# A change to a kernel

A Trainium2 kernel in raw Bass. Each change is traced through the code before it is run; then its result is given, and at the end why.

## The inputs

The reference program's inputs, by name, type and shape:

~~~text
x: float32 [1250, 768]
src: int32 [41250]
dst: int32 [41250]
L0_gnn_Wsrc: float32 [2, 768, 768]
L0_gnn_bsrc: float32 [2, 768]
L0_gnn_Wdst: float32 [2, 768, 768]
L0_gnn_bdst: float32 [2, 768]
L0_gnn_attn: float32 [2, 8, 96]
L0_gnn_ln_w: float32 [2, 768]
L0_gnn_ln_b: float32 [2, 768]
L0_gnn_on_w: float32 [768]
L0_gnn_on_b: float32 [768]
L0_mix_W_qkv: float32 [768, 2304]
L0_mix_b_qkv: float32 [2304]
L0_mix_W_out: float32 [768, 768]
L0_mix_b_out: float32 [768]
L0_ffn_in_weight: float32 [384, 768]
L0_ffn_in_bias: float32 [384]
L0_ffn_out_weight: float32 [384, 768]
~~~

## The kernel

This version passes the check below. Parts that the changes do not touch are left out, as marked.

~~~python
from contextlib import ExitStack, contextmanager
import concourse.bass as bass
from concourse import mybir
F32, BF16, I32 = mybir.dt.float32, mybir.dt.bfloat16, mybir.dt.int32
ALU, ACT, AX = mybir.AluOpType, mybir.ActivationFunctionType, mybir.AxisListType
P = 128
N, D, E = 1250, 768, 41250
LAYERS, H = 2, 8
HD = D // H
NT = -(-N // P)
FULL = N // P
LAST = N - FULL * P
KC = D // P
HALF = D // 2
HK = P // H
HW = HD + 1
QUAD = 4
HX = HD + QUAD
TX = H * HX
HM = 4
HH = H // HM
G = 4
ME = G * P
TILE_BITS = 7
UNROLL = 4
S = 32
QS = P // S
QS_BITS = 2
NS = NT * QS
TILES = (E + NS * (P - 1)) // P
NM = -(-TILES // G)
COLS = -(-NM * G // P)
# ... lines 33 to 35 left out
SP_ROWS = SPLIT * S
# ... lines 37 to 51 left out
    def __init__(self, engine, sem, at=0):
        self.engine, self.sem, self.at = engine, sem, at
# ... lines 54 to 57 left out
def allocator(nc, ctx):
    def sb(name, shape, dtype=F32):
        return ctx.enter_context(nc.sbuf_tensor(name, shape, dtype))
    return sb
@contextmanager
def signals(nc, names):
    with ExitStack() as ctx:
        sems = [ctx.enter_context(nc.semaphore(name)) for name in names]
        yield sems
        with nc.Block() as block:
            @block.sync
            def _(sp):
                for s in sems:
                    sp.sem_clear(s)
def kept_signals(nc, ctx, worn, names):
    sems = [ctx.enter_context(nc.semaphore(name)) for name in names]
    worn.extend(sems)
    return sems
# ... lines 76 to 80 left out
class Norm:
    SIGNALS = ["stats_done", "order", "applied"]
    def __init__(self, sb, name, sems, count=NT):
# ... lines 84 to 90 left out
        self.stats_done, self.order, self.applied = sems
# ... lines 92 to 102 left out
    def scales(self, step):
# ... lines 104 to 114 left out
        step(dve.tensor_scalar(self.work[:].bitcast(I32), self.var[:].bitcast(I32), 1, None, ALU.arith_shift_right))
        step(dve.tensor_scalar(self.rstd[:].bitcast(I32), self.work[:].bitcast(I32), -1.0, ROOT_SEED, ALU.mult, ALU.add))
# ... lines 117 to 135 left out
def sort_edges(src, dst, nc, iota_p, src_pad, dst_pad, unsorted, src_raw, dst_raw, **_):
    C = RAW // ME
    with nc.If(nc.values_load(unsorted[0:1, 0:1], min_val=0, max_val=E) > 0):
        with ExitStack() as ctx:
            sb = allocator(nc, ctx)
            fill = sb("so_fill", [1, RAW - E], I32)
            zeros = sb("so_zeros", [1, RAW - E], I32)
            node = sb("so_node", [P, NT])
            row_i, row, junk = sb("so_row_i", [P, ME], I32), sb("so_row", [P, ME]), sb("so_junk", [P, ME])
# ... lines 145 to 147 left out
            place = sb("so_place", [P, G], I32)
            ends = [sb(f"so_ends{k}", [P, G], I32) for k in range(2)]
# ... lines 150 to 155 left out
            with nc.Block() as block:
# ... lines 157 to 191 left out
                def _(act):
                    with act.Fori(0, C) as c:
                        act.wait_ge(placed, c + 1)
                        act.wait_ge(place_seen, c + 1)
                        act.activation(place[:], ps[:], ACT.Copy).then_inc(place_ready, 1)
# ... lines 197 to 233 left out
                            step(dve.tensor_copy(part[:, t:t + 1], upto[:, t, ME - 1:ME]))
                            step(dve.tensor_tensor(below[:, t:t + 1], below[:, t:t + 1], part[:, t:t + 1], ALU.add))
                        dve.sem_inc(ready, 1)
                        dve.wait_ge(placed, c + 1)
def stretches():
    out = []
    for j in range(G):
        at = j * NM
        while at < (j + 1) * NM:
            n = min((j + 1) * NM, (at // P + 1) * P) - at
            out.append((j, at - j * NM, at // P, at % P, n))
            at += n
    return out
# ... lines 247 to 252 stand in the diff
        iota_p=sb("iota_p", [P, 1]),
        node_of=sb("node_of", [P, 1]),
        split_of=sb("split_of", [P, 1]),
        iota_row=sb("iota_row", [P, P]),
        nodes=sb("nodes", [P, NT, D]),
        head_mask=sb("head_mask", [P, H]),
        head_rows=sb("head_rows", [P, P]),
        quarter_mask=sb("quarter_mask", [P, 2, G * HH]),
# ... lines 261 to 268 stand in the diff
        src_raw=dram("src_raw", [RAW], I32),
        dst_raw=dram("dst_raw", [RAW], I32),
        src_pad=dram("src_pad", [E + ME], I32),
        dst_pad=dram("dst_pad", [E + ME], I32),
        local_rows=dram("local_rows", [NM, G, P], BF16),
        run_flags=dram("run_flags", [NM, G, 2 * P], BF16),
        global_rows=dram("global_rows", [2 + SLOTS * P]),
        block_list=dram("block_list", [SLOTS], I32),
        table=dram("table", [NT * P, TX]),
        x_mix=dram("x_mix", [P, NT * D]),
    )
def by_head(ap):
    return ap.rearrange("p (g h r) -> p h g r", h=H, r=QUAD)
BANKS = 4
SCANS = 4
ADDS = 2 * G
EXPS = 1 + G
TAIL = 3
JOINED, ALONE = ((0, 1), (2, 3)), (4, 5)
LOOPS = (NM - TAIL) // UNROLL
assert LOOPS * UNROLL + TAIL == NM
def landed(layer, b, rounds):
    return 16 * G * (layer * len(range(b, NM, UNROLL)) + rounds)
def places_of(nc, engine, places, m, macros, count=NS):
    return nc.values_load_multi_w_load_instructions(places[0:1, bass.ds(m * G, macros * G)], engines=(engine,), min_val=0, max_val=count - 1,
                                                    skip_runtime_bounds_check_because="a count of the blocks before the last one, or a spare one")[1]
def macro(i, k):
# ... lines 296 to 302 stand in the diff
    def __init__(self, nc, sb):
        self.room = sb("ah_room", [P, 2 * G * TX])
        self.w_src, self.w_loaded = self.room[:, 0:KC * D].rearrange("p (c n) -> p c n", c=KC), nc.alloc_semaphore("ah_w_loaded")
        self.rows = [self.room[:, b * G * TX:(b + 1) * G * TX].rearrange("p (j x) -> p j x", j=G) for b in range(2)]
        self.place = [sb(f"ah_place{b}", [SP_ROWS, ME], BF16) for b in range(2)]
        self.index = [sb(f"ah_index{b}", [P, G], I32) for b in range(UNROLL)]
        self.attn_rows, self.attn_size, self.attn_sign = sb("ah_attn_rows", [KC, P]), sb("ah_attn_size", [P, KC]), sb("ah_attn_sign", [P, KC])
        self.cont_b, self.ends = sb("ah_cont_b", [P, 1], BF16), sb("ah_ends", [P, 2])
        self.pair_sign, self.sign_mask = sb("ah_pair_sign", [P, KC]), sb("ah_sign_mask", [P, KC, H])
def attend(layer, ahead, sums, table, local_rows, run_flags, src_index, dst_local, first_dst, still_first, block_of, sum_of,
           iota_row, split_of, ident, head_rows, quarter_mask, dst_rows, sems, nc, **_):
    with ExitStack() as ctx:
        def sb(name, shape, dtype=F32):
            return ctx.enter_context(nc.sbuf_tensor(f"{name}_{layer}", shape, dtype))
        def psum(name):
            return ctx.enter_context(nc.psum_tensor(f"{name}_{layer}", [P, BANK], F32))
        rows = [*ahead.rows, *(sb(f"at_rows{b}", [P, G, TX])[:] for b in range(2, UNROLL))]
        index, attn_size, pair_sign, sign_mask = ahead.index, ahead.attn_size, ahead.pair_sign, ahead.sign_mask
        place = [*ahead.place, *(sb(f"at_place{b}", [SP_ROWS, ME], BF16) for b in range(2, UNROLL))]
        relu = [sb(f"at_relu{c}", [P, ME]) for c in range(KC)]
        flags = [sb(f"at_flags{b}", [P, 2, P], BF16) for b in range(UNROLL)]
        left = [sb(f"at_left{b}", [P, P]) for b in range(2)]
        right, shifted = sb("at_right", [P, P]), sb("at_shifted", [P, P])
        rise, drop, first_max = sb("at_rise", [P, 1]), sb("at_drop", [P, G * HH]), sb("at_first_max", [P, 1])
# ... lines 327 to 332 stand in the diff
        gap, merge = sb("at_gap", [P, 2, G * HH]), sb("at_merge", [P, G, 2, HH])
        scaled = [[spread[:].rearrange("p j h d -> p (j h d)")[:, (j * HH + k) * HW:(j * HH + k + 1) * HW] for k in range(HH)] for j in range(G - 1)]
        turned = [psum(f"at_turned{c}") for c in range(BANKS)]
        heads = psum("at_heads")
# ... lines 337 to 343 stand in the diff
            return (b * KC + c) % BANKS
        def head_row(j):
            return heads[j * S:j * S + H, 0:P]
        def part(j):
            return total[j // 2][:, j % 2 * HH * HX:(j % 2 + 1) * HH * HX].rearrange("p (k d) -> p k d", k=HH)
        with nc.Block() as block:
            @block.sync
            def _(sp):
                def load_local(m, b):
                    sp.dma_start(place[b][:], local_rows[bass.ds(m, 1)].rearrange("o j e -> o (j e)").broadcast_to([SP_ROWS, ME])).then_inc(local_loaded[b], 16)
                def load_flags(m, b):
                    sp.dma_start(flags[b][:].rearrange("p k e -> p (k e)"),
                                 run_flags[bass.ds(m, 1)].rearrange("o j f -> (o j) f").unsqueeze(1).broadcast_to([G, S, 2 * P])).then_inc(flags_loaded[b], 16)
                def reload(m, b):
                    sp.wait_ge(turned_done, m * KC + KC)
                    load_local(m + UNROLL, b)
                    sp.wait_ge(scanned, m * SCANS + (SCANS + 2))
# ... lines 361 to 368 left out
                for m in range((LOOPS - 1) * UNROLL, NM - UNROLL):
                    reload(m, m % UNROLL)
            @block.gpsimd
            def _(pool):
                def gather(m, b, paced=True):
                    pool.wait_ge(index_ready, m + 1)
                    for j in range(G):
                        if paced and j == 1:
                            pool.wait_ge(scanned, (m - 3) * SCANS + 2 * SCANS)
                        if paced and j == 2:
                            pool.wait_ge(spread_ready, m - 2)
                        if paced and j == 3:
                            pool.wait_ge(totalled, (m - 3) * 2 + 1)
                        pool.sem_inc(index_seen, 1)
                        pool.indirect_dma_start(rows[b][:, j, :], None, table,
# ... lines 384 to 389 left out
                for m in range(LOOPS * UNROLL, NM):
                    gather(m, m % UNROLL)
                for b in range(UNROLL):
                    pool.wait_ge(gathered[b], landed(layer, b, len(range(b, NM, UNROLL))))
            @block.scalar
            def _(act):
                def bend(m, b, c, first=False):
                    if not first:
                        act.wait_ge(heads_done, m)
                    act.wait_ge(turned_done, m * KC + (c + 1))
                    act.activation(relu[c][:], turned[chunk(b, c)][:], ACT.Relu, scale=attn_size[:, c:c + 1]).then_inc(bent, 1)
                def drops(m, b):
                    act.wait_ge(scanned, m * SCANS + (SCANS + 2))
                    act.activation(rise[:], left[(b + 1) % 2][:, P - 1:P], ACT.Identity, bias=right[:, 0:1], scale=-1.0).then_inc(raised, 1)
                    act.wait_ge(raised, m + 2)
                    act.activation(drop[:], quarter_mask[:, 0], ACT.Relu, scale=rise[:]).then_inc(dropped, 1)
                def weights(m):
# ... lines 407 to 412 stand in the diff
                        act.activation(factor[b % 2][:, j, :], heads[:, P + j * HH:P + (j + 1) * HH], ACT.Exp,
                                       scale=first_dst[:, bass.ds(m * G + j, 1)]).then_inc(weights_ready, 1)
                def slot(turn, head, first=False, fresh=False):
                    if turn:
                        bend(turn[0], turn[1], 0, first)
                        bend(turn[0], turn[1], 1, first)
                    if head:
                        drops(head[0], head[1])
                        weights(head[0])
# ... lines 422 to 432 stand in the diff
                with act.Fori(0, LOOPS) as i:
                    for b in range(UNROLL):
                        slot(macro(i, b + 2), macro(i, b + 1))
                slot(macro(LOOPS, 2), macro(LOOPS, 1))
                slot(None, macro(LOOPS, 2))
                act.wait_ge(merged, 1)
                for j in range(1, G):
                    act.activation(merge[:, j], back[:, 0:2 * G * HH].rearrange("p (s j k) -> p j s k", s=2, j=G)[:, j], ACT.Exp,
                                   scale=first_dst[:, j:j + 1]).then_inc(merge_seen, 1)
            @block.tensor
            def _(pe):
                def turn_chunk(m, b, round, at, c):
                    if c == 0:
                        pe.wait_ge(gathered[b], landed(layer, b, round + 1))
                        pe.wait_ge(place_ready, m + 1)
                    pe.wait_ge(bent, m * KC + (c + 1))
                    for j in range(G):
                        into = turned[chunk(b, c)][:, j * P:(j + 1) * P]
                        pe.matmul(into, dst_rows[:, bass.ds(at[j], 1), c * P:(c + 1) * P].rearrange("p o d -> p (o d)"),
                                  place[b][:, j * P:(j + 1) * P], start=True, stop=False)
# ... lines 453 to 463 stand in the diff
                            pe.matmul(head_row(j), sign_mask[:, c, :], relu[c][:, j * P:(j + 1) * P], start=False, stop=False)
                    for k, (_, c) in enumerate(JOINED):
                        pe.wait_ge(joined, m * len(JOINED) + (k + 1))
                        for j in range(G):
                            last = pe.matmul(head_row(j), sign_mask[:, c, :], relu[c][:, j * P:(j + 1) * P], start=False, stop=c == JOINED[-1][1])
                    last.then_inc(heads_done, 1)
                def turn_back(m):
                    pe.wait_ge(weights_ready, m * EXPS + EXPS)
                    pe.wait_ge(scanned, m * SCANS + (SCANS + 3))
                    pe.transpose(back[:, 0:P], shifted[:], ident[:]).then_inc(turned_back, 1)
                def sum_drops(m):
                    pe.wait_ge(dropped, m + 1)
                    pe.matmul(heads[:, P:P + G * HH], head_rows[:], drop[:], start=True, stop=True).then_inc(turned_back, 1)
                def messages(m, b, pair):
                    if pair == 0:
                        pe.wait_ge(spread_ready, m + 1)
                    pe.wait_ge(added, m * ADDS + (pair + 1) * ADDS // 2)
                    for j in (2 * pair, 2 * pair + 1):
                        for h in range(H):
                            last = pe.matmul(part(j)[h % HM * S:(h % HM + 1) * S, h // HM, :], spread[:, j, h, :],
                                             rows[b][:, j, :].rearrange("p (g h r) -> p h g r", h=H, r=QUAD)[:, h], start=True, stop=True)
                    last.then_inc(totalled, 1)
                def slot(turn, head, message):
                    if turn:
                        at = places_of(nc, mybir.EngineType.PE, block_of, turn[0], 1)
                    if message:
                        for pair in range(2):
                            messages(message[0], message[1], pair)
                    if head:
                        sum_heads(head[0], head[1])
                    if turn:
                        for c in range(3):
                            turn_chunk(*turn, at, c)
                    if head:
                        turn_back(head[0])
                    if turn:
                        for c in range(3, 5):
                            turn_chunk(*turn, at, c)
                    if head:
# ... lines 503 to 508 stand in the diff
                slot(macro(0, 1), macro(0, 0), None)
                with pe.Fori(0, LOOPS) as i:
                    for b in range(UNROLL):
                        slot(macro(i, b + 2), macro(i, b + 1), macro(i, b))
                slot(macro(LOOPS, 2), macro(LOOPS, 1), macro(LOOPS, 0))
                slot(None, macro(LOOPS, 2), macro(LOOPS, 1))
                slot(None, None, macro(LOOPS, 2))
                pe.wait_ge(merge_ready, 1)
                pe.matmul(back[:, 0:2 * G * HH], head_rows[:], gap[:].rearrange("p s k -> p (s k)"), start=True, stop=True).then_inc(merged, 1)
            @block.vector
            def _(dve):
                def build_place(m, b, round):
                    dve.wait_ge(local_loaded[b], 16 * (round + 1))
                    dve.tensor_scalar(place[b][:], place[b][:], split_of[0:SP_ROWS], None, ALU.is_equal).then_inc(place_ready, 1)
                def line_up(m, fresh):
                    if not fresh:
                        dve.wait_ge(spread_ready, m)
                    dve.tensor_tensor(lined[:], over(iota_row[:, 0:S], G),
                                      rows_of(dst_local, m).unsqueeze(2).broadcast_to([P, G, S]), ALU.is_equal).then_inc(lined_ready, 1)
                def join(m):
                    for from_, c in JOINED:
                        dve.wait_ge(bent, m * KC + (BANKS + c + 1))
                        dve.scalar_tensor_tensor(relu[c][:], relu[from_][:], pair_sign[:, c:c + 1], relu[c][:], ALU.mult, ALU.add).then_inc(joined, 1)
                def scan_left(m, b, round):
                    dve.wait_ge(heads_done, m + 1)
                    dve.wait_ge(raised, m + 1)
                    dve.wait_ge(flags_loaded[b], 16 * (round + 1))
                    dve.tensor_tensor_scan(left[b % 2][:], flags[b][:, 0, :], heads[:, 0:P], left[(b + 1) % 2][:, P - 1:P],
                                           ALU.add, ALU.max).then_inc(scanned, 1)
                def scan_right(m, b):
                    dve.wait_ge(scanned, m * SCANS + (SCANS + 1))
                    dve.tensor_tensor_scan(right[:, ::-1], flags[b][:, 1, ::-1], left[b % 2][:, ::-1], -FAR, ALU.add, ALU.max).then_inc(scanned, 1)
                def shift(m):
                    dve.wait_ge(scanned, m * SCANS + (SCANS + 2))
                    dve.tensor_tensor(shifted[:], heads[:, 0:P], right[:], ALU.subtract).then_inc(scanned, 1)
                def first_maximum(m):
                    dve.scalar_tensor_tensor(first_max[:], right[:, 0:1], still_first[:, bass.ds(m, 1)], first_max[:], ALU.add, ALU.max).then_inc(scanned, 1)
                def spread_out(m, b):
                    dve.wait_ge(lined_ready, m + 1)
                    dve.wait_ge(weights_ready, m * EXPS + (EXPS + 1))
                    dve.tensor_tensor(spread[:], lined[:].unsqueeze(2).broadcast_to([P, G, H, S]),
                                      weight[:].rearrange("p (j h) -> p j h", j=G).unsqueeze(3).broadcast_to([P, G, H, S]), ALU.mult).then_inc(spread_ready, 1)
                def add_total(m, b, j, at):
                    dve.wait_ge(totalled, m * 2 + (j // 2 + 1))
                    if j == 0:
                        dve.wait_ge(weights_ready, m * EXPS + 2 * EXPS)
                        dve.wait_ge(added, m * ADDS + ADDS)
                    into = sums[:, bass.ds(at[j], 1), :].rearrange("p o (k d) -> p (o k) d", k=HH)
                    for k in range(HH):
                        dve.scalar_tensor_tensor(into[:, k], into[:, k], factor[b % 2][:, j, k:k + 1], part(j)[:, k, 0:HW],
                                                 ALU.mult, ALU.add).then_inc(added, 1)
                def copy_index(m, b):
                    dve.tensor_copy(index[b][:], rows_of(src_index, m)).then_inc(index_ready, 1)
                def slot(head, message, after=None, fresh=False, more=False):
                    if message:
                        at = places_of(nc, mybir.EngineType.DVE, sum_of, message[0], 1, NS + G - 1)
                    if head:
                        line_up(head[0], fresh)
                        join(head[0])
                    if message:
                        for j in range(G):
                            add_total(message[0], message[1], j, at)
                    if more:
                        copy_index(message[0] + UNROLL, message[1])
                    if head:
                        scan_left(*head)
                        scan_right(head[0], head[1])
                        shift(head[0])
                        first_maximum(head[0])
                    if after:
# ... lines 579 to 585 stand in the diff
                dve.sem_inc(scanned, SCANS)
                dve.sem_inc(raised, 1)
                step = Link(dve, firsts)
                step(dve.memset(known[:], 0.0))
                step(dve.tensor_copy(cont[:], cont_b[:]))
                step(dve.tensor_tensor(single[:], ends[:, 0:1], ends[:, 1:2], ALU.not_equal))
                step(dve.tensor_scalar(single[:], single[:], -FAR, None, ALU.mult))
                slot(None, None, macro(0, 2))
                slot(macro(0, 0), None, None, fresh=True)
                with dve.Fori(0, LOOPS) as i:
                    for b in range(UNROLL):
                        slot(macro(i, b + 1), macro(i, b), macro(i, b + 3), more=True)
                slot(macro(LOOPS, 1), macro(LOOPS, 0))
                slot(macro(LOOPS, 2), macro(LOOPS, 1))
                dve.wait_ge(scanned, NM * SCANS + SCANS)
                carry = left[(NM - 1) % 2]
                for j in range(1, G):
                    here, there = slice((j - 1) * S, j * S), slice(j * S, (j + 1) * S)
# ... lines 604 to 611 left out
                dve.sem_inc(merge_ready, 1)
                slot(None, macro(LOOPS, 2))
                at = places_of(nc, mybir.EngineType.DVE, block_of, 0, 1)
                dve.wait_ge(merge_seen, G - 1)
                dve.wait_ge(added, NM * ADDS + ADDS)
                for j in range(1, G):
                    spare = sums[:, NS + j - 1, :].rearrange("p (k d) -> p k d", k=HH)
                    for k in range(HH):
                        dve.tensor_scalar(scaled[j - 1][k], spare[:, k], merge[:, j, 0, k:k + 1], None, ALU.mult).then_inc(firsts, 1)
                step.at += HH * (G - 1)
                for j in range(1, G):
                    into = sums[:, bass.ds(at[j], 1), :].rearrange("p o (k d) -> p (o k) d", k=HH)
                    dve.wait_ge(firsts, step.at)
                    for k in range(HH):
                        dve.scalar_tensor_tensor(into[:, k], into[:, k], merge[:, j, 1, k:k + 1], scaled[j - 1][k], ALU.mult, ALU.add).then_inc(firsts, 1)
                    step.at += HH
                dve.wait_ge(firsts, step.at)
# ... lines 629 to 633 left out
def load_and_mix(keep, x, src, dst, W_qkv, b_qkv, nodes_t, kv, wq, q_bias, wq_loaded, q_bias_loaded, nc, nodes, ident, iota_p, node_of, iota_row,
                 row_valid, head_mask, head_rows, quarter_mask, src_pad, dst_pad, unsorted, **_):
    with ExitStack() as ctx:
        sb = allocator(nc, ctx)
# ... lines 638 to 642 left out
        zeros = sb("mx_zeros", [1, ME], I32)
        here_i, next_i = sb("mx_here_i", [EP, ER], I32), sb("mx_next_i", [EP, ER], I32)
        here, after, falls = sb("mx_here", [EP, ER]), sb("mx_after", [EP, ER]), sb("mx_falls", [EP, ER])
# ... lines 646 to 652 left out
        (kv_bias_loaded, made, pad_zero, zeros_made, masked, pairs_loaded, padded, counted, summed, checked, stats_done, scaled, node_ready,
         turned_done, turned_copied, key_done, key_taken, low_ready, exp_done, value_done, value_taken, kv_in, kv_done, kv_taken, order,
         cleared) = keep(["mx_" + s for s in (
             "kv_bias_loaded", "made", "pad_zero", "zeros_made", "masked", "pairs_loaded", "padded", "counted", "summed", "checked", "stats_done",
             "scaled", "node_ready", "turned_done", "turned_copied", "key_done", "key_taken", "low_ready", "exp_done", "value_done",
             "value_taken", "kv_in", "kv_done", "kv_taken", "order", "cleared")])
# ... lines 659 to 661 left out
        with nc.Block() as block:
# ... lines 663 to 681 left out
            def _(pool):
                pool.memset(ident[:], 0.0).then_inc(made, 1)
                pool.memset(row_valid[:], 1.0).then_inc(made, 1)
                pool.wait_ge(made, 2)
                pool.affine_select(out=ident[:], in_=ident[:], compare_op=ALU.not_equal, fill=1.0, base=0,
# ... lines 687 to 691 left out
                for q in range(QS):
                    pool.wait_ge(made, 5 + q)
                    pool.iota(node_of[q * S:(q + 1) * S], [[0, 1]], base=0, channel_multiplier=1,
# ... lines 695 to 699 left out
            def _(act):
# ... lines 701 to 706 left out
                def copy_turned(t):
                    act.wait_ge(turned_done, t + 1)
                    act.activation(nodes_t[:, :, t * P:(t + 1) * P], turned[:, 0:D].rearrange("p (c n) -> p c n", c=KC), ACT.Copy).then_inc(turned_copied, 1)
                def key_exp(t):
                    act.wait_ge(low_ready, t + 1)
                    act.activation(key_low[:], key_low[:], ACT.Exp).then_inc(exp_done, 1)
# ... lines 713 to 731 left out
            def _(pe):
                def turn(t):
# ... lines 734 to 736 left out
                    for c in range(KC):
                        last = pe.transpose(turned[:, c * P:(c + 1) * P], nodes[:, t, c * P:(c + 1) * P], ident[:])
# ... lines 739 to 774 left out
            def _(dve):
# ... lines 776 to 794 left out
                def make_masks():
                    dve.wait_ge(made, 4)
                    dve.tensor_reduce(head_mask[:], by_head(ident[:]), AX.XY, ALU.add).then_inc(masked, 1)
                    quarters = ident[:].rearrange("p (j a m) -> p j a m", j=QS, m=HM)[:, :, 0:HH, :]
# ... lines 799 to 802 left out
                    dve.tensor_copy(head_rows[:].rearrange("p (m d) -> p m d", m=HM), head_of[:].unsqueeze(2).broadcast_to([P, HM, S])).then_inc(masked, 1)
# ... lines 804 to 835 left out
                for b in range(2):
                    dve.memset(value[b][:, :, P:], 1.0).then_inc(cleared, 1)
                dve.memset(kv[:], 0.0).then_inc(cleared, 1)
                dve.wait_ge(cleared, 3)
# ... lines 840 to 853 left out
def mix_queries_out_and_index(keep, ahead, Wsrc, W_qkv, nodes_t, kv, wq, q_bias, wq_loaded, q_bias_loaded, out_loads, x, dst, w_out, out_bias, offset, out_loaded, mixed_t, x_mix, nc, ident, iota_p, node_of, split_of, iota_row, src_index,
                      dst_local, first_dst, still_first, block_of, sum_of, src_pad, dst_pad, local_rows, global_rows, run_flags, block_list, **_):
    with ExitStack() as ctx:
        sb = allocator(nc, ctx)
# ... lines 858 to 862 left out
        before = sb("ix_before", [1, 1])
        dst_i, dst_f, junk = sb("ix_dst_i", [EP, ER], I32), sb("ix_dst_f", [EP, ER]), sb("ix_junk", [EP, ER])
# ... lines 865 to 867 left out
        split_i = sb("ix_split_i", [P, 1], I32)
        size, size_i, none = sb("ix_size", [P, NS]), sb("ix_size_i", [P, NS], I32), sb("ix_none", [P, NS])
        tile_no, step_to = sb("ix_tile_no", [P, COLS]), sb("ix_step", [P, NS - 1])
        passed, share = sb("ix_passed", [P, COLS, NS - 1]), sb("ix_share", [P, COLS, NS - 1])
        quarter = sb("ix_quarter", [P, COLS], I32)
        blk, blk_i, shift = sb("ix_blk", [P, COLS]), sb("ix_blk_i", [P, COLS], I32), sb("ix_shift", [P, COLS])
        base, base_i, valid, end = sb("ix_base", [P, COLS]), sb("ix_base_i", [P, COLS], I32), sb("ix_valid", [P, COLS]), sb("ix_end", [P, COLS])
        rows_i, rows = (wq[b][:].rearrange("p c n -> p (c n)")[:, 0:COLS * 2 * P].rearrange("p (c k n) -> p c k n", c=COLS, k=2) for b in range(2))
        rows_i = rows_i.bitcast(I32)
# ... lines 877 to 880 left out
        row, same, near, diff = (sb("ix_" + s, [1, NM, G]) for s in ("row", "same", "near", "diff"))
# ... lines 882 to 897 left out
        with nc.Block() as block:
            @block.sync
            def _(sp):
# ... lines 901 to 920 left out
                sp.dma_start(block_of[:].rearrange("o (m j) -> o m j", j=G), block_list[0:G * NM].rearrange("(o j m) -> o m j", o=1, j=G),
# ... lines 922 to 938 left out
            def _(act):
                act.wait_ge(bias_turned, 1)
                for k in range(STEPS):
# ... lines 942 to 947 left out
                    act.activation(low[k % 2][:, 0:size], low[k % 2][:, 0:size], ACT.Exp, scale=-1.0).then_inc(q_exp, 1)
# ... lines 949 to 959 left out
            def _(pe):
# ... lines 961 to 999 left out
                def turn_lists():
                    pe.wait_ge(cols_ready, 2)
                    for c in range(COLS):
                        for k, what in enumerate((rows[:, c, 0, :], local[:, c, :])):
                            pe.transpose(ps[:, 1 + k, c * P:(c + 1) * P], what, ident[:]).then_inc(summed, 1)
                def send_nodes():
                    pe.wait_ge(cols_ready, 3)
                    pe.matmul(ps[:, 0, 0:NM * G], ones_b[:], dst_local[0:1].rearrange("p m j -> p (m j)"), start=True, stop=True).then_inc(summed, 1)
                def send_firsts():
                    pe.wait_ge(cols_ready, 4)
                    for j in range(G):
                        pe.matmul(ps[j * S:(j + 1) * S, 1, 0:NM], ones[0:1, 0:S], near[:, :, j], start=True, stop=True).then_inc(summed, 1)
# ... lines 1012 to 1017 left out
            def _(dve):
# ... lines 1019 to 1054 left out
                def count_blocks(blocks):
                    for b in blocks:
                        step(dve.tensor_scalar(junk[:], dst_f[:], float((b + 1) * S), None, ALU.is_lt, ALU.add,
# ... lines 1058 to 1086 left out
                def bound_tiles():
# ... lines 1088 to 1092 left out
                    step(dve.tensor_scalar(shift[:], blk[:], float(-S), 1.0, ALU.mult, ALU.add))
                    step(dve.tensor_tensor(mask[:], over(iota_row[:, 0:P], COLS), valid[:].unsqueeze(2).broadcast_to([P, COLS, P]), ALU.is_lt))
                def list_rows():
                    dve.wait_ge(gathered, 32 * COLS)
                    step(dve.tensor_copy(rows[:], rows_i[:]))
                    step(dve.tensor_tensor(rows[:, :, 0, :], rows[:, :, 0, :], mask[:], ALU.mult))
                    step(dve.scalar_tensor_tensor(glob[:], rows[:, :, 1, :], 1.0, mask[:], ALU.add, ALU.mult))
                    step(dve.tensor_scalar(glob[:], glob[:], -1.0, None, ALU.add))
                    dve.sem_inc(lists_made, 1)
                    step(dve.tensor_tensor(local[:], rows[:, :, 1, :], shift[:].unsqueeze(2).broadcast_to([P, COLS, P]), ALU.add))
# ... lines 1103 to 1113 left out
                def copy_columns():
                    dve.wait_ge(summed, 1 + 2 * COLS)
                    for k, columns in enumerate((src_index, dst_local)):
                        step(dve.tensor_copy(columns[:, 0:NM], ps[:, 1 + k, 0:G * NM].rearrange("p (j m) -> p m j", j=G)))
                    dve.sem_inc(cols_ready, 1)
                    step(dve.memset(src_index[:, NM:], 0))
                def compare_firsts():
                    step(dve.tensor_copy(diff[:], dst_local[0:1]))
                    step(dve.tensor_tensor(near[:], diff[:], diff[:, 0:1, :].broadcast_to([1, NM, G]), ALU.is_equal))
                    dve.wait_ge(blocks_loaded, 16)
                    step(dve.tensor_copy(row[:].rearrange("p m j -> p (m j)"), block_of[:]))
                    step(dve.tensor_tensor(same[:], row[:], row[:, 0:1, :].broadcast_to([1, NM, G]), ALU.is_equal))
# ... lines 1126 to 1129 left out
                    step(dve.tensor_tensor(diff[:], spare[:].unsqueeze(1).broadcast_to([1, NM, G]), row[:], ALU.subtract))
# ... lines 1131 to 1133 left out
                    step(dve.tensor_copy(sum_of[:], row[:].rearrange("p m j -> p (m j)")))
                def spread_firsts():
                    dve.wait_ge(summed, 2 + 2 * COLS)
                    step(dve.tensor_scalar(first_dst[:], ps[:, 0, 0:NM * G], node_of[:], -1.0, ALU.is_equal, ALU.mult))
                    dve.wait_ge(summed, 2 + 2 * COLS + G)
                    step(dve.tensor_copy(still_first[:], ps[:, 1, 0:NM]))
# ... lines 1140 to 1187 left out
        sb = allocator(nc, ctx)
# ... lines 1189 to 1227 left out
    def ready(self, engine, t, kind=0):
# ... lines 1229 to 1236 left out
class Settle:
    def __init__(self, nc, sb, psum, name, layer, sums, nodes, ident, ln_w, ln_b, norms, spare_ps=None, spared=0):
        self.spare_ps, self.spared = spare_ps, spared
        self.norms, self.parts = norms, norms.parts
        self.layer, self.sums, self.nodes, self.ident, self.ln_w, self.ln_b = layer, sums, nodes, ident, ln_w, ln_b
# ... lines 1242 to 1245 left out
        self.inverse = sb(name + "_inverse", [P, H])
# ... lines 1247 to 1255 left out
    def move(self, pe, t):
        if t >= (2 if self.spare_ps is not None and t < self.spared else 1):
            pe.wait_ge(self.averaged, t - 1 if self.spare_ps is not None and t < self.spared else t)
        for k in range(HH):
            for m in range(HM):
                for q in range(QS):
                    last = pe.matmul(self.target(t)[q * S:(q + 1) * S, k, m * HW:(m + 1) * HW], self.ident[:, m * S:(m + 1) * S],
                                     self.sums[:, q * NT + t, k * HW:(k + 1) * HW], start=True, stop=True)
        last.then_inc(self.moved, 1)
    def heads(self, ap):
        return ap.rearrange("p (k m d) -> p k m d", k=HH, m=HM)
    def take(self, step, t):
# ... lines 1268 to 1271 left out
        inverse = self.inverse[:].rearrange("p (k m) -> p k m", k=HH)
# ... lines 1273 to 1277 left out
        dve.tensor_tensor(self.heads(self.mean[t % 2][:]), self.target(t)[:, :, 0:HM * HW].rearrange("p k (m d) -> p k m d", m=HM)[:, :, :, 0:HD],
                          inverse.unsqueeze(3).broadcast_to([P, HH, HM, HD]), ALU.mult).then_inc(self.averaged, 1)
    def bend(self, act, t):
# ... lines 1281 to 1285 left out
        act.activation(self.bent[t % 2][:], self.bent[t % 2][:], ACT.Exp, scale=-1.0).then_inc(self.exp_done, 1)
# ... lines 1287 to 1315 left out
def heads_half(ap, half):
    return ap.rearrange("p (g x) -> p g x", x=H * QUAD)[:, :, half * H * QUAD // 2:(half + 1) * H * QUAD // 2]
def turnover(layer, ahead, Wsrc, bsrc, Wdst, bdst, attn, ln_w, ln_b, sums, dst_rows, worn, index_ready, place_ready, local_loaded, gathered, nc, ident, split_of, local_rows, nodes, table, head_mask,
             src_index, run_flags, global_rows, **_):
    with ExitStack() as ctx:
        sb = allocator(nc, ctx)
# ... lines 1322 to 1341 left out
        settle = Settle(nc, sb, moved_ps, f"se{layer}", layer - 1, sums, nodes, ident, ln_w, ln_b, RowNorms(nc, sb, name + "_norms", TURN_PARTS, 1), ps[1], 3) if layer else None
# ... lines 1343 to 1350 left out
        with nc.Block() as block:
            @block.gpsimd
            def _(pool):
# ... lines 1354 to 1364 left out
                for c in range(KC):
                    pool.dma_start(ahead.attn_rows[c:c + 1, :], attn.rearrange("l h d -> (l h d)")[layer * D:(layer + 1) * D]
                                 .rearrange("(h c g r) -> c g h r", c=KC, g=HK // QUAD, r=QUAD)[c:c + 1]).then_inc(attn_rows_loaded, 16)
                for j in range(G):
                    quarter, first, last = slice(j * S, (j + 1) * S), 1 + j * NM * P, (j + 1) * NM * P
                    pool.dma_start(ahead.cont_b[quarter], run_flags[0:1, j, 0:1].broadcast_to([S, 1])).then_inc(ends_loaded, 16)
                    for k, at in enumerate((first, last)):
                        pool.dma_start(ahead.ends[quarter, k:k + 1], global_rows[at:at + 1].rearrange("(o e) -> o e", o=1).broadcast_to([S, 1])).then_inc(ends_loaded, 16)
# ... lines 1373 to 1382 left out
                for b in range(2):
                    for j in range(G):
                        pool.sem_inc(rest_cleared, 1)
                        pool.indirect_dma_start(ahead.rows[b][:, j, :], None, table,
# ... lines 1387 to 1395 left out
            def _(sp):
# ... lines 1397 to 1422 left out
                for t in range(NT):
                    sp.wait_ge(split_done, 2 * (SPLIT * t + SPLIT))
                    for q in range(QS if t + 1 < NT else QS // 2):
                        sp.dma_start(dst_rows[:, t + q * NT, :], parts[t % 2][q * S:(q + 1) * S, :, :]).then_inc(parts_moved[t % 2], 16)
# ... lines 1427 to 1431 left out
            def _(act):
                def copy_turned(i):
# ... lines 1434 to 1436 left out
                    act.activation(buffer(i), turned[:, 0:D].rearrange("p (c n) -> p c n", c=KC), ACT.Copy).then_inc(node_t_ready, 1)
                def split(t):
                    if t > 1:
                        act.wait_ge(parts_moved[t % 2], MOVES * (t // 2))
                    for s in range(SPLIT):
                        for half in range(2):
                            act.wait_ge(split_ready, 2 * (SPLIT * t + s) + half + 1)
                            act.activation(heads_half(parts[t % 2][:, s, :], half), heads_half(dst_row[:], half), ACT.Copy).then_inc(split_done, 1)
                def scale_attn():
                    act.wait_ge(attn_loaded, 16)
                    act.activation(by_head(attn_lin[:]), prod[:].rearrange("p (h g r) -> p h g r", h=H, r=QUAD), ACT.Copy, scale=SLOPE).then_inc(attn_ready, 1)
# ... lines 1448 to 1472 left out
                for q in range(QS // 2, QS):
                    act.dma_start(dst_rows[:, NT - 1 + q * NT, :], parts[(NT - 1) % 2][q * S:(q + 1) * S, :, :]).then_inc(parts_moved[(NT - 1) % 2], 16)
            @block.tensor
            def _(pe):
                def turn_tile(i):
# ... lines 1478 to 1482 left out
                    for c in range(KC):
                        last = pe.transpose(turned[:, c * P:(c + 1) * P], nodes[:, t, c * P:(c + 1) * P], ident[:])
# ... lines 1485 to 1526 left out
                pe.transpose(moved_ps[:, 0, 0:KC], ahead.attn_rows[:], ident[0:KC, 0:KC]).then_inc(attn_turned, 1)
# ... lines 1528 to 1532 left out
            def _(dve):
                step, settling = Link(dve, order), Link(dve, settle.order) if settle else None
                def add_bias(i, row, offset, ready=()):
                    for half in range(2):
                        heads = slice(half * H // 2, (half + 1) * H // 2)
                        dve.wait_ge(product_done, 2 * i + half + 1)
                        step(dve.tensor_tensor(by_head(row[:, 0:D])[:, heads], ps[i % 2][:, half, 0:HALF].rearrange("p (h g r) -> p h g r", h=H // 2, r=QUAD),
                                               offset[:, half * HALF:(half + 1) * HALF].rearrange("p (h g r) -> p h g r", h=H // 2, r=QUAD), ALU.add))
# ... lines 1541 to 1543 left out
                def source(t):
# ... lines 1545 to 1549 left out
                    step(dve.tensor_reduce(row[:, D + 1::QUAD], by_head(prod[:]), AX.XY, ALU.add))
# ... lines 1551 to 1619 left out
def finish(on_w, in_weight, in_bias, out_weight, out, ln_w, ln_b, sums, nc, ident, nodes, x_mix, **_):
    with ExitStack() as ctx:
        sb = allocator(nc, ctx)
# ... lines 1623 to 1636 left out
        (gain_loaded, w_in_loaded, w_out_loaded, w_turned, w_ready, order, h_centred, h_squared, h_shrunk, summed_up, y_centred, y_squared, scaled,
         node_ready, turned_done, node_t_ready, hidden_done, hidden_ready, out_done, added, stored) = ctx.enter_context(signals(nc, ["fi_" + s for s in (
             "gain_loaded", "w_in_loaded", "w_out_loaded", "w_turned", "w_ready", "order", "h_centred", "h_squared", "h_shrunk", "summed_up",
             "y_centred", "y_squared", "scaled", "node_ready", "turned_done", "node_t_ready", "hidden_done", "hidden_ready", "out_done", "added",
# ... lines 1641 to 1643 left out
        settle = Settle(nc, sb, moved_ps, "se", LAYERS - 1, sums, nodes, ident, ln_w, ln_b, norms, out_ps, AHEAD)
# ... lines 1645 to 1648 left out
        with nc.Block() as block:
# ... lines 1650 to 1664 left out
            def _(sp):
# ... lines 1666 to 1675 left out
                for t in range(NT):
                    n = P if t < FULL else LAST
                    sp.wait_ge(added, 2 * t + 2)
# ... lines 1679 to 1681 left out
            def _(act):
# ... lines 1683 to 1697 left out
                def copy_turned(t):
# ... lines 1699 to 1701 left out
                    act.activation(node_t[t % 2][:], turned[:, 0:D].rearrange("p (c n) -> p c n", c=KC), ACT.Copy).then_inc(node_t_ready, 1)
# ... lines 1703 to 1708 left out
                def turn_weight(c):
                    act.wait_ge(w_turned, c + 1)
                    act.activation(w_in[:, :, c * P:(c + 1) * P], turned[:, 0:D].rearrange("p (c n) -> p c n", c=KC), ACT.Copy).then_inc(w_ready, 1)
# ... lines 1712 to 1745 left out
            def _(pe):
                def turn_node(t):
# ... lines 1748 to 1750 left out
                    for c in range(KC):
                        last = pe.transpose(turned[:, c * P:(c + 1) * P], nodes[:, t, c * P:(c + 1) * P], ident[:])
# ... lines 1753 to 1762 left out
                def put_out(t):
                    pe.wait_ge(hidden_ready, HC * (t + 1))
                    for half in range(2):
                        if t:
                            pe.wait_ge(added, 2 * t + half - 1)
# ... lines 1768 to 1773 left out
                def turn_weights():
                    pe.wait_ge(w_in_loaded, 16)
                    for c in range(HC):
                        if c:
                            pe.wait_ge(w_ready, c)
                        for n in range(KC):
                            last = pe.transpose(turned[:, n * P:(n + 1) * P], w_in_rows[:, c, n * P:(n + 1) * P], ident[:])
# ... lines 1781 to 1805 left out
            def _(dve):
# ... lines 1807 to 1821 left out
                def add(t):
                    dve.wait_ge(node_ready, t + 1)
                    for half in range(2):
                        row = y[:, t, half * HALF:(half + 1) * HALF]
                        dve.wait_ge(out_done, 2 * t + half + 1)
                        dve.tensor_tensor(row, out_ps[:, half, 0:HALF], row, ALU.add).then_inc(added, 1)
# ... lines 1828 to 1865 left out
def program(nc, x, src, dst, Wsrc, bsrc, Wdst, bdst, attn, ln_w, ln_b, on_w, on_b, W_qkv, b_qkv, W_out, b_out,
            in_weight, in_bias, out_weight, out):
    with ExitStack() as ctx:
        k = persistent(nc, allocator(nc, ctx))
        sums = allocator(nc, ctx)("sums", [P, NS + G - 1, HH * HW])
        sems = attend_signals(nc)
        with ExitStack() as inner, ExitStack() as held:
# ... lines 1873 to 1875 left out
            for layer in range(LAYERS):
                turnover(layer, ahead, Wsrc, bsrc, Wdst, bdst, attn, ln_w, ln_b, sums, dst_rows, worn=sems[0:-UNROLL] if layer else worn,
                         index_ready=sems[AT_SIGNALS.index("index_ready")], place_ready=sems[AT_SIGNALS.index("place_ready")],
                         local_loaded=sems[len(AT_SIGNALS):len(AT_SIGNALS) + 2], gathered=sems[-UNROLL:], **k)
                if layer == 0:
                    held.close()
                attend(layer, ahead, sums, dst_rows=dst_rows, sems=sems, **k)
# ... lines 1883 to 1902 left out
~~~

## The check

Each version is built for the chip and then run in the instruction-level simulator with its race detector on. The run must end, and the outputs must be finite and agree with the reference within bounds. A version can fail by a data race, a semaphore race, a deadlock, NaN or inf, wrong values, a read of memory that it has not written, or a refusal by the build. The simulator fills memory that was never written with NaN and refuses most reads of bytes that still belong to an earlier tile. The race detector takes semaphore waits and drains, with what follows from them, as order. Queue order serves between TensorE's matmuls and transposes, except in the row-tile case below; on another engine it does not order a compute instruction's write after an earlier compute instruction's read, whatever the distance. It also counts as data races, when nothing orders them, two engines on one PSUM bank and 32-partition quadrant, reads included; two matmuls from different row tiles of one tiling mode into one bank and quadrant; and two Pool instructions in which different Q7 cores both read or both write the same 16 partitions, the cores being counted from each operand's start partition. A wait on an engine's compute instruction covers its earlier compute instructions. Most reads of SBUF or PSUM bytes last written under another tensor's name are refused, padding included.

## Change 1, to the kernel above

~~~diff
--- before.py
+++ after.py
@@ -247,6 +247,7 @@
 def persistent(nc, sb):
     def dram(name, shape, dtype=F32):
         return nc.dram_tensor(name, shape, dtype).ap()
+    numbers = sb("block_and_sum_of", [S + 1, NM * G], I32)
     return dict(
         nc=nc,
         ident=sb("ident", [P, P]),
@@ -261,8 +262,8 @@
         row_valid=sb("row_valid", [P, NT]),
         src_index=sb("src_index", [P, NM + UNROLL, G], I32),
         dst_local=sb("dst_local", [P, NM, G], BF16),
-        block_of=sb("block_of", [1, NM * G], I32),
-        sum_of=sb("sum_of", [1, NM * G], I32),
+        block_of=numbers[0:1],
+        sum_of=numbers[S:S + 1],
         first_dst=sb("first_dst", [P, NM * G]),
         still_first=sb("still_first", [P, NM]),
         unsorted=sb("unsorted", [1, 1], I32),
@@ -296,7 +297,7 @@
     return i * UNROLL + k, k % UNROLL, i + k // UNROLL
 AT_SIGNALS = ("cleared", "index_ready", "index_seen", "place_ready", "turned_done", "bent", "heads_done", "scanned", "raised", "dropped",
               "turned_back", "weights_ready", "lined_ready", "spread_ready", "totalled", "added", "firsts", "merge_ready", "merged",
-              "merge_seen", "joined")
+              "merge_seen", "joined", "linear_ready")
 def attend_signals(nc):
     return [nc.alloc_semaphore("at_" + s) for s in (*AT_SIGNALS, *(f"{s}{b}" for s in ("local_loaded", "flags_loaded", "gathered") for b in range(UNROLL)))]
 class Ahead:
@@ -327,6 +328,7 @@
         weight = sb("at_weight", [P, G * H])
         factor = [sb(f"at_factor{b}", [P, G, HH]) for b in range(2)]
         lined = sb("at_lined", [P, G, S])
+        linear = sb("at_linear", [P, G * S])
         spread = sb("at_spread", [P, G, H, S])
         reached, known, apart = sb("at_reached", [P, 1]), sb("at_known", [P, 1]), sb("at_apart", [P, 1])
         cont, single, cont_b, ends = sb("at_cont", [P, 1]), sb("at_single", [P, 1]), ahead.cont_b, ahead.ends
@@ -337,7 +339,7 @@
         back = psum("at_back")
         total = [psum(f"at_total{b}") for b in range(2)]
         (cleared, index_ready, index_seen, place_ready, turned_done, bent, heads_done, scanned, raised, dropped, turned_back, weights_ready,
-         lined_ready, spread_ready, totalled, added, firsts, merge_ready, merged, merge_seen, joined) = sems[0:len(AT_SIGNALS)]
+         lined_ready, spread_ready, totalled, added, firsts, merge_ready, merged, merge_seen, joined, linear_ready) = sems[0:len(AT_SIGNALS)]
         local_loaded, flags_loaded, gathered = (
             sems[len(AT_SIGNALS) + k * UNROLL:len(AT_SIGNALS) + (k + 1) * UNROLL] for k in range(3))
         def chunk(b, c):
@@ -407,6 +409,8 @@
                     act.wait_ge(turned_back, 2 * m + 1)
                     act.activation(weight[:].rearrange("p (j h) -> p j h", j=G), back[:, 0:P].rearrange("p (j r) -> p j r", j=G)[:, :, 0:H],
                                    ACT.Exp).then_inc(weights_ready, 1)
+                def line_linear(m, b):
+                    act.activation(linear[:].rearrange("p (j r) -> p j r", j=G)[:, :, 0:H], rows[b][:, :, D + 1::QUAD], ACT.Copy).then_inc(linear_ready, 1)
                 def factors(m, b):
                     act.wait_ge(turned_back, 2 * m + 2)
                     for j in range(G):
@@ -422,11 +426,13 @@
                     if turn:
                         bend(turn[0], turn[1], 2, first)
                         bend(turn[0], turn[1], 3, first)
+                        line_linear(*turn[0:2])
                         bend(turn[0], turn[1], 4, first)
                     if head:
                         factors(head[0], head[1])
                     if turn:
                         bend(turn[0], turn[1], 5, first)
+                act.wait_ge(cleared, 3)
                 act.sem_inc(bent, BANKS)
                 slot(macro(0, 0), None, first=True)
                 slot(macro(0, 1), macro(0, 0))
@@ -453,11 +459,12 @@
                         last = pe.matmul(into, rows[b][:, j, c * P:(c + 1) * P], ident[:],
                                          is_transpose=True, start=False, stop=True)
                     last.then_inc(turned_done, 1)
+                def turn_linear(m):
+                    pe.wait_ge(scanned, m * SCANS + SCANS)
+                    pe.wait_ge(linear_ready, m + 1)
+                    pe.matmul(heads[:, 0:P], linear[:], ident[:], is_transpose=True, start=True, stop=False)
                 def sum_heads(m, b):
-                    pe.wait_ge(scanned, m * SCANS + SCANS)
                     pe.wait_ge(weights_ready, m * EXPS + EXPS)
-                    for j in range(G):
-                        pe.matmul(head_row(j), rows[b][:, j, D + 1::QUAD], ident[:], start=True, stop=False)
                     for c in ALONE:
                         pe.wait_ge(bent, m * KC + (BANKS + c + 1))
                         for j in range(G):
@@ -503,6 +510,7 @@
                         sum_drops(head[0])
                     if turn:
                         turn_chunk(*turn, at, 5)
+                        turn_linear(turn[0])
                 pe.sem_inc(weights_ready, EXPS)
                 pe.sem_inc(added, ADDS)
                 slot(macro(0, 0), None, None)
@@ -579,7 +587,7 @@
                         build_place(*after)
                     if head:
                         spread_out(head[0], head[1])
-                dve.memset(heads[:, 0:P], 0.0).then_inc(cleared, 1)
+                dve.memset(linear[:], 0.0).then_inc(cleared, 1)
                 dve.memset(left[1][:], -FAR).then_inc(cleared, 1)
                 dve.memset(first_max[:], -FAR).then_inc(cleared, 1)
                 dve.wait_ge(cleared, 3)
~~~

### Trace

1. The hunks in order.
   - `persistent`: a new SBUF tensor `numbers` [33, NM*G] I32.
   - `block_of` becomes partition 0 of `numbers`, and `sum_of` becomes partition 32.
   - `AT_SIGNALS` gains `linear_ready` at the end.
   - `attend`: a new SBUF tensor `linear` [128, 128] F32.
   - The semaphore unpacking gains `linear_ready`.
   - ScalarE: a new `line_linear`, which copies 8 columns of each `rows[b][:, j]` into `linear`.
   - ScalarE slot: `line_linear` is called between bends 3 and 4, and `act.wait_ge(cleared, 3)` is added at the head.
   - TensorE: a new `turn_linear`, one transpose of `linear` into `heads[:, 0:P]`. `sum_heads` loses the wait on `scanned` and the four start matmuls.
   - TensorE slot: `turn_linear(turn[0])` is called after chunk 5.
   - VectorE: the memset of `heads[:, 0:P]` becomes a memset of `linear`.

2. `numbers`. Both views are one row of NM*G int32. `places[0:1, ...]` indexes row 0 of each view, so `block_of` reads partition 0 and `sum_of` partition 32. The writers are the DMA into `block_of[:]` and `step(dve.tensor_copy(sum_of[:], ...))`. The second has one input at partition 0 and an output at partition 32. It has no pair of SBUF inputs in different quadrants, and 32 is a quadrant start. The written bytes carry the same tensor name as the bytes read. The size per partition drops by one row. This closes.

3. Semaphore indexing. `local_loaded` and the others are sliced with `len(AT_SIGNALS)`, and `gathered=sems[-UNROLL:]` counts from the end. `worn=sems[0:-UNROLL]` includes `linear_ready`. The extra name shifts all the slices consistently.

4. First write of `linear`. VectorE memsets all of it and increments `cleared`; three increments are made there. ScalarE now waits `cleared, 3` before its first slot, so its copy into columns j*32 to j*32+7 follows the memset. TensorE reads after `linear_ready`, which follows both. TX = 8*100 = 800, so `D + 1::QUAD` is 769, 773, ..., 797: eight columns, as H needs. The copy's shapes are [128, 4, 8] on both sides.

5. Does `line_linear(m)` read gathered rows? It follows bend(m, 3), which waits `turned_done` m*6+4. TensorE's chunk 0 of m waited `gathered[b]` before that. Ordered.

6. Is `linear` overwritten before TensorE has read it? `line_linear(m+1)` follows bend(m+1, 0), which waits `heads_done, m + 1`. That is incremented at the end of `sum_heads(m)`, issued after `turn_linear(m)`, and matmuls complete in program order. Ordered.

7. Unwritten PSUM. With the memset of `heads` gone, partitions 8 to 31 of each quadrant must come from elsewhere. The transpose of a [128, 128] tile writes all 128 partitions of columns 0 to 127, zeros in the spare rows, before `scan_left` reads them through `heads_done`. This closes.

8. Accumulation bits. The transpose has `start=True`, so it clears the bits of the whole `heads` bank and sets those of columns 0 to 127; the Trainium skill's PSUM page says that an fp32 transpose sets its bits. Could `sum_drops`, also `start=True` in that bank, clear them before the sums are added? TensorE's order for turn m, head m-1 is `sum_heads(m-1)`, chunks 0-2, `turn_back(m-1)`, chunks 3-4, `sum_drops(m-1)`, chunk 5, `turn_linear(m)`. The next slot begins with messages and `sum_heads(m)`. No `sum_drops` stands between `turn_linear(m)` and `sum_heads(m)`. The values accumulate correctly.

9. Old values of `heads[:, 0:P]`. VectorE reads them in `scan_left(m-1)` and `shift(m-1)`. `turn_linear(m)` waits `scanned` m*4+4; with the initial 4, that is all four scans of m-1. Ordered against VectorE.

10. Other readers of the `heads` bank. `sum_drops(m-1)` writes `heads[:, P:P+16]`, and ScalarE's `factors(m-1)` reads `heads[:, P + j * HH:...]` in four activations, each incrementing `weights_ready`. The bank is 512 fp32, so columns 0-127 and 128-143 share one bank and all four quadrants. Does anything order `factors(m-1)` before `turn_linear(m)`?

11. In the old code the first write into the bank for m was in `sum_heads(m)`, behind `pe.wait_ge(weights_ready, m * EXPS + EXPS)`. With the initial 5 and 5 per macro (one for weights, four for factors), that count covers all the factors of m-1. The wait stays in `sum_heads`, but `turn_linear` is now issued before it, and its own waits are only `scanned` and `linear_ready`.

12. Test `linear_ready`, m = 1. ScalarE's slot(turn 1, head 0) runs bends 0 and 1, drops(0), weights(0), bends 2 and 3, `line_linear(1)`, bend 4, then `factors(0)`. `linear_ready` = 2 is reached before `factors(0)`, so it does not cover those reads.

13. Test the wait of chunk 5: `bent` >= 1*6+6 = 12. With the initial 4 that is 8 bends: six of macro 0 and bends (1,0) and (1,1), both ahead of `factors(0)`. `scanned` >= 8 covers VectorE's scans of macro 0. None of them waits for the factors of macro 0: `spread_out(0)` needs `weights_ready` 6 only, and `add_total(0)`, which needs 10, comes in a later VectorE slot. The last `weights_ready` wait on TensorE before `turn_linear(1)` is `turn_back(0)`'s 5, the initial value.

14. Conversely, `factors(0)` waits `turned_back, 2`, which `sum_drops(0)` supplies. TensorE then has only chunk 5 and `turn_linear(1)` to do, while ScalarE does four activations, with bend(1,4) in front of them. The reads and the transpose's write are unordered and close in time. For a middle m the same counts hold: `linear_ready` m+1 and `bent` 6m+6 both precede `factors(m-1)`.

15. Deadlock. `turn_linear(0)` needs `scanned` 4 (VectorE's initial increment) and `linear_ready` 1, which needs `cleared` 3 and `turned_done` 4; none depends on it. For m, `scanned` 4m+4 needs `heads_done` m and `raised` m, from earlier parts of the slots, and the messages of m-2, issued earlier in the same TensorE slot. No cycle appears.

16. Weighing. The views, zero fill, accumulation bits and `linear` reuse close. The open place is the `heads` bank: TensorE's `turn_linear(m)` writes columns 0-127 while ScalarE's `factors(m-1)` may be reading columns 128-143 of the same bank and quadrants. The skill's PSUM page says that different columns of a bank still collide, and the check counts it as a data race. It arises first at m = 1 in layer 0, on every macro thereafter. The forecast is a data race by PSUM bank conflict.

Verdict before the run: it fails with a data race (chance of passing: 4 in 100).

### Result

The version failed with a data race.

~~~text
PsumBankConflict: PSUM bank conflict (core 0): PE WRITE(at_heads_0) and the earlier Activation READ(at_heads_0) both use PSUM bank 4, partitions 0-31, and nothing orders them: the earlier instruction is Activation instruction #172 and engine PE is only synchronized with Activation instructions through #167.
Prior Instruction I-4177 : ACT Activation out=[dt.float32@at_factor0_0_set+6:[[8, 128], [1, 2]]] in=[dt.float32@at_heads_0_set+134:[[512, 128], [1, 2]], 0, dt.float32@first_dst_set+3:[[364, 128], [1, 1]], 0] func=ActivationFunctionType.Exp  update:S[at_weights_ready]++1
Current Instruction I-5004 :  PE Matmult wait:S[at_linear_ready]>=2 out=[dt.float32@at_heads_0_set:[[512, 128], [1, 128]]] in=[dt.float32@ident_set:[[128, 128], [1, 128]], dt.float32@at_linear_0_set:[[128, 128], [1, 128]]] start_tensor_calc=True stop_tensor_calc=False is_transpose=True tile_size=(128, 128) tile_position=(0, 0) 
~~~

## Trying a fix

Steps 10 to 14 found this: in `at_heads_0`, bank 4, PE #5004, `turn_linear(1)`, overlaps Activation #172, a `factors(0)` read; PE is ordered only through #167. A repair must place the `weights_ready` wait of step 11 before the transpose; moving it from `sum_heads` suffices.

~~~diff
--- before.py
+++ after.py
@@ -463,7 +463,7 @@
                     pe.wait_ge(scanned, m * SCANS + SCANS)
                     pe.wait_ge(linear_ready, m + 1)
+                    pe.wait_ge(weights_ready, m * EXPS + EXPS)
                     pe.matmul(heads[:, 0:P], linear[:], ident[:], is_transpose=True, start=True, stop=False)
                 def sum_heads(m, b):
-                    pe.wait_ge(weights_ready, m * EXPS + EXPS)
                     for c in ALONE:
                         pe.wait_ge(bent, m * KC + (BANKS + c + 1))
~~~

At m = 1 the count 10 covers all four activations of `factors(0)`; at m = 0 the initial 5 suffices. `factors(m-1)` needs `sum_drops(m-1)` and chunk 4 of m, both issued before `turn_linear(m)`, so no cycle arises. `sum_heads(m)` stays behind the moved wait in TensorE order. The remaining risk is a hidden fault in accumulating onto the transpose or in reusing `rows`; the printed chain through `totalled` and `index_ready` orders the latter. Chance of passing: 86 in 100.

The patched version passed the check.

The run confirms that moving the wait removes the reported conflict and that no second fault stops the check; the patched version was not run on a chip. The patch cures the fault and keeps the whole change. The word "must" before the patch is too strong: if ScalarE called `line_linear(m)` after `factors(m-1)`, `linear_ready` would cover those reads as well (untested). The chain through `index_ready` also rests on the count that semaphore holds when `attend` begins, which is set in left-out lines. It gives up an overlap: the messages of m-1, issued after `turn_linear(m)`, now also follow `factors(m-1)`. Issuing `turn_linear` after them, behind the wait in `sum_heads`, is another place to mend, untested.

## Why change 1 failed

The deciding rule comes from the check and the skill's PSUM page: two engines on one bank and quadrant collide, even in disjoint columns. In the original kernel the `weights_ready` wait in `sum_heads` stood ahead of the first `heads` write of each macro. By that page a chip that overlaps the two accesses raises `PSUM_COLLISION`, and readers mostly get wrong data. A chip was not run.

The trace in hindsight. The forecast was right. Steps 10 to 13 decided it: step 11 found the wait left behind in `sum_heads`, and steps 12 and 13 tested `linear_ready`, `bent` and `scanned` against the factor reads.

Step 10 has false words: "writes `heads[:, P:P+16]`". G * HH is 4 * 2 = 8, so the slice is `P:P+8`. Its "128-143" should be 128-135, and step 16 repeats the error with "columns 128-143". The reported offset +134 with two elements ends at column 135. The bank conclusion is unaffected.

The result settles the doubt over whether another wait covers the factors. The trace named no second fault, and the patched version passed without showing one.

To carry over. When a PSUM write is moved earlier on its queue, past a wait, list every other engine's reads and writes in the whole bank and quadrant, other columns included. Check that, for each of those engines, a remaining wait, directly or through a chain of waits, covers the last of its accesses that must come before the moved write.
